# Shared-expert phase of the mixture moved into hardware loops with credited semaphores; routing groups, scatter start and expert weight loads rearranged

A Trainium2 kernel in raw Bass, reviewed for correctness before it was run.

## The reference

~~~python
import numpy as np
import jax
import jax.numpy as jnp
def _softmax(x, axis=-1):
    return jax.nn.softmax(x, axis=axis)
def _gelu(x):
    return jax.nn.gelu(x, approximate=True)
def _silu(x):
    return jax.nn.silu(x)
def _sigmoid(x):
    return jax.nn.sigmoid(x)
def _layernorm(x, axis=-1, eps=1e-05):
    m = jnp.mean(x, axis=axis, keepdims=True)
    v = jnp.var(x, axis=axis, keepdims=True)
    return (x - m) / jnp.sqrt(v + eps)
def _scatter_add(tgt, idx, src, axis=0):
    return tgt.at[idx].add(src)
def _segment_sum(src, seg, n):
    return jax.ops.segment_sum(src, seg, n)
kernel_name = 'mk_adaln_d1_jaxref_r8_049148'
def setup_inputs(seed: int=0):
    np.random.seed(seed)
    _w = jnp.asarray
    def _L0_attn_setup():
        import jax, jax.numpy as jnp
        import numpy as np
        H = 16
        NOPE = 64
        ROPE = 64
        QK = NOPE + ROPE
        VD = 128
        QR = 682
        KVR = 32
        D = 256
        THETA = 128000.0
        EPS = 1e-06
        def rmsnorm(x, w):
            var = jnp.mean(jnp.square(x.astype(jnp.float32)), axis=-1, keepdims=True)
            return (x * jax.lax.rsqrt(var + EPS)).astype(x.dtype) * w
        def _pair_permute(t):
            b, h, s, d = t.shape
            return t.reshape(b, h, s, d // 2, 2).swapaxes(-1, -2).reshape(b, h, s, d)
        def _rotate_half(t):
            t1, t2 = jnp.split(t, 2, axis=-1)
            return jnp.concatenate([-t2, t1], axis=-1)
        def _rope(q_pe, k_pe, seq_len):
            inv_freq = 1.0 / THETA ** (jnp.arange(0, ROPE, 2, dtype=jnp.float32) / ROPE)
            pos = jnp.arange(seq_len, dtype=jnp.float32)
            freqs = pos[:, None] * inv_freq[None, :]
            emb = jnp.concatenate([freqs, freqs], axis=-1)
            cos = jnp.cos(emb)[None, None]
            sin = jnp.sin(emb)[None, None]
            q_pe = _pair_permute(q_pe)
            k_pe = _pair_permute(k_pe)
            q_pe = q_pe * cos + _rotate_half(q_pe) * sin
            k_pe = k_pe * cos + _rotate_half(k_pe) * sin
            return (q_pe, k_pe)
        key = jax.random.key(seed)
        ks = jax.random.split(key, 8)
        s = 0.02
        return {'x': jax.random.normal(ks[0], (2, 256, D), dtype=jnp.float32), 'q_a_w': jax.random.normal(ks[1], (QR, D), dtype=jnp.float32) * s, 'q_a_ln': jnp.ones((QR,), dtype=jnp.float32), 'q_b_w': jax.random.normal(ks[2], (H * QK, QR), dtype=jnp.float32) * s, 'kv_a_w': jax.random.normal(ks[3], (KVR + ROPE, D), dtype=jnp.float32) * s, 'kv_a_ln': jnp.ones((KVR,), dtype=jnp.float32), 'kv_b_w': jax.random.normal(ks[4], (H * (NOPE + VD), KVR), dtype=jnp.float32) * s, 'o_w': jax.random.normal(ks[5], (D, H * VD), dtype=jnp.float32) * s}
    _L0_attn_in = _L0_attn_setup()
    def _L0_ffn_setup():
        import jax, jax.numpy as jnp
        import numpy as np
        NUM_EXPERTS = 32
        TOP_K = 6
        N_GROUPS = 4
        N_LIMITED_GROUPS = 2
        key = jax.random.key(seed)
        ks = jax.random.split(key, 8)
        H, M = (256, 176)
        SH = 2 * M
        s = 0.02
        return {'hidden_states': jax.random.normal(ks[0], (4, 256, H), jnp.float32), 'gate_w': jax.random.normal(ks[1], (H, NUM_EXPERTS), jnp.float32) * s, 'w_gate': jax.random.normal(ks[2], (NUM_EXPERTS, H, M), jnp.float32) * s, 'w_up': jax.random.normal(ks[3], (NUM_EXPERTS, H, M), jnp.float32) * s, 'w_down': jax.random.normal(ks[4], (NUM_EXPERTS, M, H), jnp.float32) * s, 'sw_gate': jax.random.normal(ks[5], (H, SH), jnp.float32) * s, 'sw_up': jax.random.normal(ks[6], (H, SH), jnp.float32) * s, 'sw_down': jax.random.normal(ks[7], (SH, H), jnp.float32) * s}
    _L0_ffn_in = _L0_ffn_setup()
    _L0_c = _w((lambda *s: np.random.randn(*s).astype(np.float32) * 0.05)(1, 256))
    _L0_wmod = _w((lambda *s: np.random.randn(*s).astype(np.float32) * 0.05)(256, 6 * 256) * 256 ** (-0.5))
    _d = {'L0_attn_x': _L0_attn_in['x'], 'L0_attn_q_a_w': _L0_attn_in['q_a_w'], 'L0_attn_q_a_ln': _L0_attn_in['q_a_ln'], 'L0_attn_q_b_w': _L0_attn_in['q_b_w'], 'L0_attn_kv_a_w': _L0_attn_in['kv_a_w'], 'L0_attn_kv_a_ln': _L0_attn_in['kv_a_ln'], 'L0_attn_kv_b_w': _L0_attn_in['kv_b_w'], 'L0_attn_o_w': _L0_attn_in['o_w'], 'L0_ffn_gate_w': _L0_ffn_in['gate_w'], 'L0_ffn_w_gate': _L0_ffn_in['w_gate'], 'L0_ffn_w_up': _L0_ffn_in['w_up'], 'L0_ffn_w_down': _L0_ffn_in['w_down'], 'L0_ffn_sw_gate': _L0_ffn_in['sw_gate'], 'L0_ffn_sw_up': _L0_ffn_in['sw_up'], 'L0_ffn_sw_down': _L0_ffn_in['sw_down'], 'L0_c': _L0_c, 'L0_wmod': _L0_wmod}
    _x0 = _d['L0_attn_x']
    _d['L0_attn_x'] = jax.random.normal(jax.random.fold_in(jax.random.key(seed), 1), (1, 2048, 256), dtype=_x0.dtype)
    del _x0
    return _d
def reference(L0_attn_x, L0_attn_q_a_w, L0_attn_q_a_ln, L0_attn_q_b_w, L0_attn_kv_a_w, L0_attn_kv_a_ln, L0_attn_kv_b_w, L0_attn_o_w, L0_ffn_gate_w, L0_ffn_w_gate, L0_ffn_w_up, L0_ffn_w_down, L0_ffn_sw_gate, L0_ffn_sw_up, L0_ffn_sw_down, L0_c, L0_wmod):
    def _L0_attn_ref(x, q_a_w, q_a_ln, q_b_w, kv_a_w, kv_a_ln, kv_b_w, o_w):
        import jax, jax.numpy as jnp
        import numpy as np
        H = 16
        NOPE = 64
        ROPE = 64
        QK = NOPE + ROPE
        VD = 128
        QR = 682
        KVR = 32
        D = 256
        THETA = 128000.0
        EPS = 1e-06
        def rmsnorm(x, w):
            var = jnp.mean(jnp.square(x.astype(jnp.float32)), axis=-1, keepdims=True)
            return (x * jax.lax.rsqrt(var + EPS)).astype(x.dtype) * w
        def _pair_permute(t):
            b, h, s, d = t.shape
            return t.reshape(b, h, s, d // 2, 2).swapaxes(-1, -2).reshape(b, h, s, d)
        def _rotate_half(t):
            t1, t2 = jnp.split(t, 2, axis=-1)
            return jnp.concatenate([-t2, t1], axis=-1)
        def _rope(q_pe, k_pe, seq_len):
            inv_freq = 1.0 / THETA ** (jnp.arange(0, ROPE, 2, dtype=jnp.float32) / ROPE)
            pos = jnp.arange(seq_len, dtype=jnp.float32)
            freqs = pos[:, None] * inv_freq[None, :]
            emb = jnp.concatenate([freqs, freqs], axis=-1)
            cos = jnp.cos(emb)[None, None]
            sin = jnp.sin(emb)[None, None]
            q_pe = _pair_permute(q_pe)
            k_pe = _pair_permute(k_pe)
            q_pe = q_pe * cos + _rotate_half(q_pe) * sin
            k_pe = k_pe * cos + _rotate_half(k_pe) * sin
            return (q_pe, k_pe)
        B, S, _ = x.shape
        q = rmsnorm(x @ q_a_w.T, q_a_ln) @ q_b_w.T
        q = q.reshape(B, S, H, QK).transpose(0, 2, 1, 3)
        q_nope, q_pe = (q[..., :NOPE], q[..., NOPE:])
        ckv = x @ kv_a_w.T
        c, k_pe = (ckv[..., :KVR], ckv[..., KVR:])
        k_pe = k_pe[:, None, :, :]
        kv = rmsnorm(c, kv_a_ln) @ kv_b_w.T
        kv = kv.reshape(B, S, H, NOPE + VD).transpose(0, 2, 1, 3)
        k_nope, v = (kv[..., :NOPE], kv[..., NOPE:])
        q_pe, k_pe = _rope(q_pe, k_pe, S)
        query = jnp.concatenate([q_nope, q_pe], axis=-1)
        key = jnp.concatenate([k_nope, jnp.broadcast_to(k_pe, (B, H, S, ROPE))], axis=-1)
        scale = 1.0 / jnp.sqrt(jnp.float32(QK))
        scores = jnp.einsum('bhsd,bhtd->bhst', query, key) * scale
        attn = jax.nn.softmax(scores.astype(jnp.float32), axis=-1).astype(query.dtype)
        out = jnp.einsum('bhst,bhtd->bhsd', attn, v)
        out = out.transpose(0, 2, 1, 3).reshape(B, S, H * VD)
        return out @ o_w.T
    def _L0_ffn_ref(hidden_states, gate_w, w_gate, w_up, w_down, sw_gate, sw_up, sw_down):
        import jax, jax.numpy as jnp
        import numpy as np
        NUM_EXPERTS = 32
        TOP_K = 6
        N_GROUPS = 4
        N_LIMITED_GROUPS = 2
        B, S, H = hidden_states.shape
        E, K = (NUM_EXPERTS, TOP_K)
        x = hidden_states.reshape(-1, H)
        T = x.shape[0]
        scores = jax.nn.sigmoid(x @ gate_w)
        original_scores = scores
        epg = E // N_GROUPS
        sg = scores.reshape(T, N_GROUPS, epg)
        group_scores = jnp.max(sg, axis=-1)
        _, top_groups = jax.lax.top_k(group_scores, N_LIMITED_GROUPS)
        mask = jnp.ones((T, N_GROUPS), dtype=bool)
        mask = mask.at[jnp.arange(T)[:, None], top_groups].set(False)
        sg = jnp.where(mask[:, :, None], -jnp.inf, sg)
        masked_scores = sg.reshape(T, E)
        _, selected_experts = jax.lax.top_k(masked_scores, K)
        weights = jnp.take_along_axis(original_scores, selected_experts, axis=-1)
        weights = weights / jnp.sum(weights, axis=-1, keepdims=True)
        sel_flat = selected_experts.ravel()
        x_exp = jnp.repeat(x, K, axis=0)
        sort_idx = jnp.argsort(sel_flat)
        xs = x_exp[sort_idx]
        group_sizes = jnp.bincount(sel_flat, length=E).astype(jnp.int32)
        g = jax.lax.ragged_dot(xs, w_gate, group_sizes)
        u = jax.lax.ragged_dot(xs, w_up, group_sizes)
        d = jax.lax.ragged_dot(jax.nn.silu(g) * u, w_down, group_sizes)
        unsort_idx = jnp.argsort(sort_idx)
        out = d[unsort_idx].reshape(T, K, H)
        expert_out = jnp.sum(out * weights[..., None], axis=1)
        shared = jax.nn.silu(x @ sw_gate) * (x @ sw_up) @ sw_down
        return (expert_out + shared).reshape(B, S, H)
    x = L0_attn_x
    mod = (_silu(L0_c) @ L0_wmod).reshape(L0_c.shape[0], 6, 1, -1)
    sa, ca, ga, sb, cb, gb = (mod[:, 0], mod[:, 1], mod[:, 2], mod[:, 3], mod[:, 4], mod[:, 5])
    ga = (2 * (ga >= 0) - 1) * jnp.maximum(jnp.abs(ga), 0.25)
    gb = (2 * (gb >= 0) - 1) * jnp.maximum(jnp.abs(gb), 0.25)
    h = _layernorm(x, axis=-1) * (1 + ca) + sa
    x = x + ga * _L0_attn_ref(h, L0_attn_q_a_w, L0_attn_q_a_ln, L0_attn_q_b_w, L0_attn_kv_a_w, L0_attn_kv_a_ln, L0_attn_kv_b_w, L0_attn_o_w)
    h = _layernorm(x, axis=-1) * (1 + cb) + sb
    x = x + gb * _L0_ffn_ref(h, L0_ffn_gate_w, L0_ffn_w_gate, L0_ffn_w_up, L0_ffn_w_down, L0_ffn_sw_gate, L0_ffn_sw_up, L0_ffn_sw_down)
    return x
_drawn_inputs = setup_inputs
def setup_inputs(seed=0):
    import zlib
    import numpy as np
    out = dict(_drawn_inputs(seed))
    spreads = {'L0_attn_q_a_ln': (1.0, 0.6), 'L0_attn_kv_a_ln': (1.0, 0.6)}
    factors = {'L0_attn_q_a_w': 8.0,
     'L0_attn_q_b_w': 8.0,
     'L0_attn_kv_a_w': 8.0,
     'L0_attn_kv_b_w': 8.0,
     'L0_attn_o_w': 8.0,
     'L0_ffn_gate_w': 8.0,
     'L0_ffn_w_gate': 8.0,
     'L0_ffn_w_up': 8.0,
     'L0_ffn_w_down': 8.0,
     'L0_ffn_sw_gate': 8.0,
     'L0_ffn_sw_up': 8.0,
     'L0_ffn_sw_down': 8.0,
     'L0_c': 8.0,
     'L0_wmod': 8.0}
    for name, (base, spread) in spreads.items():
        noise = np.random.default_rng([zlib.crc32(name.encode()), seed]).standard_normal(out[name].shape)
        drawn = base * np.exp(spread * noise) if base else spread * noise
        out[name] = jnp.asarray(drawn.astype(out[name].dtype))
    for name, factor in factors.items():
        out[name] = (out[name] * factor).astype(out[name].dtype)
    return out
~~~

## The kernel before

This version passed the check below.

Parts that the change does not touch are left out, as marked.

~~~python
from contextlib import ExitStack
import numpy as np
import concourse.bass as bass
from concourse import mybir
F32 = mybir.dt.float32
F32R = mybir.dt.float32r
F16 = mybir.dt.float16
I32 = mybir.dt.int32
U32 = mybir.dt.uint32
ALU = mybir.AluOpType
ACT = mybir.ActivationFunctionType
AX = mybir.AxisListType
ds = bass.ds
P = 128
S = 2048
D = 256
T = S // P
DK = D // P
H = 16
ROPE = 64
HALF = ROPE // 2
C = 32
QK = 128
V = 128
KA = ROPE + C
KS = KA + 1
QR = 682
RT = -(-QR // P)
RL = QR - (RT - 1) * P
HC = H * C
QC = 512
E = 32
TOPK = 6
GROUPS = 4
EPG = E // GROUPS
M = 176
MH = M // 2
RW = D + 1 + TOPK
WIN = DK * 2 * M
WOUT = 2 * D
SLOT_TILES = S * TOPK // P + E
STEPS_V = 4 * 4 + 2
MX = 2 * T
SCALE = float(1.0 / np.sqrt(np.float32(QK)))
STEPS = 32
P_SCALE = 2.0 ** 14
C_SCALE = 16.0
CP = 64
NB = 8
# ... lines 50 to 62 left out
def program(nc, a, out):
    top = ExitStack()
    with top:
        def sb(stack, name, cols, dt=F32, parts=P):
            return stack.enter_context(nc.sbuf_tensor(name, [parts, cols], dt))
# ... lines 68 to 75 left out
        slots_dram = nc.dram_tensor("expert_rows", [E * S + 4 * P, RW], F32, kind="Internal").ap()
        ranked_dram = nc.dram_tensor("ranked_out", [SLOT_TILES * P + TOPK * S, D], F32, kind="Internal").ap()
# ... lines 78 to 90 left out
def mods_and_weights(nc, a, x, ident, ones, mod, wov, hT, weff, c_hi, c_lo, cosq, sinq, k_hi, k_lo, cbar):
    st = ExitStack()
    with st:
        def sb(name, cols, dt=F32):
            return st.enter_context(nc.sbuf_tensor(name, [P, cols], dt))
        def pb(name, banks=1):
            return st.enter_context(nc.psum_tensor(name, [P, 512 * banks], F32))
        def sem(name):
            return st.enter_context(nc.semaphore(name))
# ... lines 100 to 168 left out
        NLW = 9
# ... lines 170 to 215 left out
        def _(act):
# ... lines 217 to 220 left out
            def keep_turned(n, u):
                act.wait_ge(ht_mm, n + 3)
                act.wait_ge(kv_mm, n + 1)
                act.copy(hTb[:, u * D:(u + 1) * D], pt[u][:, 0:D]).then_inc(ht_ready, 1)
                act.copy(hT[:, :].rearrange("p (k s) -> p k s", k=DK)[:, :, ds(n * P, P)],
                         pt[u][:, 0:D].rearrange("p (k s) -> p k s", k=DK)).then_inc(ht_ready, 1)
# ... lines 227 to 466 left out
def attention(nc, hT, weff, c_hi, c_lo, cosq, sinq, k_hi, k_lo, ident, a, routing, slots_dram, cbar):
    st = ExitStack()
    with st:
        def sb(name, cols, dt=F32):
            return st.enter_context(nc.sbuf_tensor(name, [P, cols], dt))
        def pb(name, cols=QC):
            return st.enter_context(nc.psum_tensor(name, [P, cols], F32))
        def sem(name):
            return st.enter_context(nc.semaphore(name))
# ... lines 476 to 557 left out
        def _(act):
            w3 = weff[:, :].rearrange("p (k n) -> p k n", k=DK)
            def copy_wq(h):
                act.copy(wq[:, :].rearrange("p (k n) -> p k n", k=DK), w3[:, :, ds(h * KA, KA)]).then_inc(wq_ready, 1)
            def head(h, more=True):
                for s in range(STEPS):
# ... lines 564 to 580 left out
        def _(v):
# ... lines 582 to 595 left out
            def maximum(n, m):
                v.wait_ge(max_mm, MX * m + n + 1)
                v.tensor_reduce(maxes[:, n:n + 1], p_m[n % 2][:, :], AX.X, ALU.max).then_inc(max_used, 1)
                if n == MX - 1:
                    v.wait_ge(max_used, MX * m + MX + 2)
# ... lines 601 to 658 left out
        def _(pe):
# ... lines 660 to 683 left out
            def turn(m, use):
# ... lines 685 to 688 left out
                last.then_inc(x_mm, 1)
            def scores(part, kt, m, half, rows_use):
                if part == 0:
                    if kt == 0:
# ... lines 693 to 701 left out
            def weigh(kt, m):
# ... lines 703 to 705 left out
                for part, (cc, pp) in enumerate(((c_hi, prob_hi[kt % NB]), (c_lo, prob_hi[kt % NB]),
                                                 (c_hi, prob_lo[kt % NB]))):
                    for j in range(2):
                        last = pe.matmul(p_o[j * CP:(j + 1) * CP, :], cc[:, kt * CP:(kt + 1) * CP],
                                         pp[:, j * QC:(j + 1) * QC], start=(kt == 0 and part == 0),
                                         stop=(kt == 15 and part == 2))
                last.then_inc(o_mm, 1)
            def half_head(h, half, first=False, more=True, after=True):
                m = 2 * h + half
                for g in range(4):
                    at = plan(g, first, more, after)
                    for slot in range(12):
                        kt, part = 4 * g + 2 + slot // 3, slot % 3
                        if kt < 16:
                            scores(part, kt, m, half, None)
                        elif more:
                            scores(part, kt - 16, m + 1, 1 - half, x_use(m, ("row", 1)))
                        for what in at[slot]:
                            kind, c = what
                            if kind == "max":
                                maximum(c, m + 1, 1 - half)
                            elif kind == "turn":
# ... lines 728 to 743 left out
            for kt in range(2):
                for part in range(3):
                    scores(part, kt, 0, 0, 3)
            project(0, 0, 1, 4)
            half_head(0, 0, first=True)
            half_head(0, 1)
            with nc.Fori(1, H - 1, engines=[pe.engine], hint_back_edge=True) as h:
                half_head(h, 0)
                half_head(h, 1)
# ... lines 753 to 755 left out
def ffn(nc, a, x, ident, mod, wov, cbar, routing, slots_dram, ranked_dram, out):
    outer = ExitStack()
    with outer:
        weight = outer.enter_context(nc.sbuf_tensor("weight", [P, T * 8], F32))
        mixture(nc, a, x, ident, mod, wov, cbar, routing, weight, slots_dram, ranked_dram)
        combine(nc, x, weight, ranked_dram, out)
def mixture(nc, a, x, ident, mod, wov, cbar, routing, weight, slots_dram, ranked_dram):
    st = ExitStack()
    with st:
        def sb(name, cols, dt=F32, parts=P):
            return st.enter_context(nc.sbuf_tensor(name, [parts, cols], dt))
        def pb(name):
            return st.enter_context(nc.psum_tensor(name, [P, 512], F32))
        def sem(name):
            return st.enter_context(nc.semaphore(name))
        U = 8
        UNITS = 2 * T
        PADG = 16
        PADE = E + 8
        GROUP = ((0, 2), (2, 8), (8, 16))
        gate, lower, limits, numbers, tokens, own, regions = routing
        ones = sb("ones2", P)
        chosen_before = [regions] + [sb(f"chosen_before{n}", E) for n in range(len(GROUP))]
        ws = [sb("ws0", WIN + WOUT), sb("ws1", WIN + WOUT)]
        ctb = [sb("ctb0", HC), sb("ctb1", HC)]
        stats = sb("stats2", T * 6)
        mv = sb("mv2", T * 2)
        rstd = sb("rstd2", T)
        mcol = sb("mcol", 2 * DK)
        hall = sb("hall", T * RW)
        h2T = sb("h2T", T * D)
        sc = sb("sc", T * E)
        tmp = sb("tmp", T * E)
# ... lines 789 to 814 left out
        rows = [sb(f"rows{n}", RW) for n in range(U)]
        w = [sb(f"w{n}", WIN + WOUT) for n in range(U)]
        later = sb("later", TOPK)
        count = sb("count", 2)
        dest = [sb(f"dest{n}", 1, U32) for n in range(U)]
        rT = [sb("rT0", D), sb("rT1", D)]
        ex = [sb("ex0", M), sb("ex1", M)]
        hid = [sb("hid0", M), sb("hid1", M)]
        hidT = [sb("hidT0", 2 * P, parts=MH), sb("hidT1", 2 * P, parts=MH)]
        y = [sb(f"y{n}", D) for n in range(U)]
        bank = [pb(f"bank{n}") for n in range(8)]
        p_ct = p_g = bank[0:2]
        p_y = bank[2:4]
        p_t = p_h = bank[4:6]
        p_l, p_pos = bank[6], bank[7]
# ... lines 830 to 845 left out
        l_mm = sem("l_mm3")
        sc_ready = sem("sc_ready3")
        chosen_ready = sem("chosen_ready3")
        before_ready = sem("before_ready3")
        pos_mm = sem("pos_mm3")
        cnt_mm = sem("cnt_mm3")
        spread_ready = sem("spread_ready3")
        spread_mm = sem("spread_mm3")
        tables = sem("tables3")
        slots_ready = sem("slots_ready3")
        scattered = sem("scattered3")
        folded = sem("folded3")
        sg_mm = sem("sg_mm3")
        s_silued = sem("s_silued3")
        s_hid = sem("s_hid3")
        sh_mm = sem("sh_mm3")
        sh_used = sem("sh_used3")
        sd_mm = sem("sd_mm3")
        s_added = sem("s_added3")
        row_ld = [sem(f"row_ld{n}") for n in range(U)]
        w_ld = [sem(f"w_ld{n}") for n in range(U)]
        r_mm = sem("r_mm")
        r_used = sem("r_used")
        g_mm = sem("g_mm")
        silued = sem("silued")
        hid_ready = sem("hid_ready")
        h_mm = sem("h_mm")
        h_used = sem("h_used")
        y_mm = sem("y_mm4")
        y_ready = sem("y_ready")
        issued = sem("issued")
        ranked = [sem(f"ranked{n}") for n in range(U)]
        block = st.enter_context(nc.Block())
        END = len(GROUP) - 1
        CREDIT = {r_mm: U, r_used: 2, g_mm: 2, hid_ready: 2, h_mm: 2, h_used: 2, y_mm: U, y_ready: 2}
        t3 = lambda z, n=E: z[:, :].rearrange("p (t n) -> p t n", n=n)
        @block.sync
        def _(sp):
            for s, n in CREDIT.items():
                sp.sem_inc(s, n)
            for n in range(2):
                sp.dma_start(ws[n][:, :], a["experts"][E + n, :, :]).then_inc(ld_ws, 16)
            def load_weights(i, u):
                e = sp.value_load(tile_expert[0:1, ds(i + u, 1)], min_val=0, max_val=E - 1)
                sp.wait_ge(y_mm, i + u + 1)
                sp.dma_start(w[u][:, :], a["experts"][ds(e, 1), :, :].rearrange("a p n -> (a p) n")).then_inc(w_ld[u], 16)
            def load_rows(i, u, first=False):
                r = sp.value_load(tile_row[0:1, ds(i + u, 1)], min_val=0, max_val=E * S)
                if not first:
                    sp.wait_ge(y_ready, i + u - U + 3)
                sp.dma_start(rows[u][:, :], slots_dram[ds(r, P), :]).then_inc(row_ld[u], 16)
            sp.wait_ge(tables, 2)
            for u in range(U):
                load_weights(0, u)
            sp.wait_ge(scattered, 16 * TOPK * T)
            for u in range(U):
                load_rows(0, u, first=True)
            with sp.Fori(1, SLOT_TILES // U) as trip_no:
                i = trip_no * U
                for u in range(U):
# ... lines 906 to 908 left out
        def _(gp):
# ... lines 910 to 912 left out
            step(gp.memset(gpad[:, :].rearrange("p (t n) -> p t n", t=T)[:, :, 8:PADG], 2.0))
            step(gp.memset(gkey[:, :], 2.0))
            step(gp.memset(ekey[:, :], 2.0))
            gp.memset(epad[:, :].rearrange("p (t n) -> p t n", t=T)[:, :, E:PADE], 2.0).then_inc(pads, 1)
            gp.wait_ge(pads, 1)
            gp.tensor_copy(t3(hall, RW)[:, :, D], tokens[:, :]).then_inc(pads, 1)
            gp.wait_ge(pads, 2)
            gp.wait_ge(ld_ws, 32)
            for n in range(2):
                down = ws[n][0:MH, WIN:WIN + WOUT].rearrange("p (k d) -> p k d", k=2)
                gate_b = mod[0:MH, 5 * D:6 * D].rearrange("p (k d) -> p k d", k=1).to_broadcast([MH, 2, D])
                gp.tensor_tensor(down, down, gate_b, ALU.mult).then_inc(folded, 1)
            for g, (first, last) in enumerate(GROUP):
                gp.wait_ge(slots_ready, g + 1)
                for t in range(first, last):
                    for j in range(TOPK):
                        gp.indirect_dma_start(
                            out=slots_dram[0:E * S, :],
                            out_offset=bass.IndirectOffsetOnAxis(ap=slot[:, t * 8 + j:t * 8 + j + 1], axis=0),
                            in_=hall[:, t * RW:(t + 1) * RW], in_offset=None).then_inc(scattered, 16)
            with gp.Fori(0, SLOT_TILES // U) as trip_no:
                for u in range(U):
                    gp.wait_ge(y_ready, trip_no * U + u + 3)
                    gp.sem_inc(issued, 1)
                    gp.indirect_dma_start(
# ... lines 938 to 942 left out
        def _(act):
            def copy_turned(t):
                act.wait_ge(ct_mm, t + 1)
                if t >= 2:
                    act.wait_ge(att_mm, t - 1)
                act.copy(ctb[t % 2][:, :], p_ct[t % 2][:, :]).then_inc(ct_ready, 1)
            def modulate(dst, src, done):
                for k in range(DK):
# ... lines 951 to 956 left out
            for t in range(T + 2):
                if 1 <= t <= T:
                    act.wait_ge(t_mm, t)
                    modulate(h2T[:, (t - 1) * D:t * D], p_t[(t - 1) % 2], t_ready)
                if t + 2 < T:
                    copy_turned(t + 2)
                if t < T:
                    act.wait_ge(var_ready, t + 1)
                    act.activation(rstd[:, t:t + 1], rstd[:, t:t + 1], ACT.Sqrt).then_inc(root_ready, 1)
                for g, (first, last) in enumerate(GROUP):
                    if last + 1 == t:
                        cols = slice(first * E, last * E)
                        act.wait_ge(l_mm, last)
                        act.activation(sc[:, cols], p_l[:, cols], ACT.Exp, scale=-1.0).then_inc(sc_ready, 1)
            act.preload_act_table(ACT.Silu)
            def shared_silu(n):
                act.wait_ge(sg_mm, n + 1)
                if n >= 2:
                    act.wait_ge(s_hid, n - 1)
                act.activation(ex[n % 2][:, :], p_g[n % 2][:, 0:M], ACT.Silu).then_inc(s_silued, 1)
            def shared_hidden(n):
                act.wait_ge(sh_mm, n + 1)
                if n >= 2:
                    act.wait_ge(sd_mm, n - 1)
                act.copy(hidT[n % 2][:, :], p_h[n % 2][0:MH, 0:2 * P]).then_inc(sh_used, 1)
            for n in range(2):
                shared_silu(n)
            for n in range(UNITS):
                shared_hidden(n)
                if n + 2 < UNITS:
                    shared_silu(n + 2)
            def copy_rows(n, u):
                act.wait_ge(r_mm, n + U + 1)
                act.wait_ge(g_mm, n + 1)
                modulate(rT[u % 2], p_r[u % 2], r_used)
            def silu_gate(n, u):
                act.wait_ge(g_mm, n + 3)
                act.wait_ge(hid_ready, n + 1)
                act.activation(ex[u % 2][:, :], p_g[u % 2][:, 0:M], ACT.Silu).then_inc(silued, 1)
            def copy_hidden(n, u):
                act.wait_ge(h_mm, n + 3)
                act.wait_ge(y_mm, n + U - 1)
                act.copy(hidT[u % 2][:, :], p_h[u % 2][0:MH, 0:2 * P]).then_inc(h_used, 1)
            def trip(n, u, left=U):
                copy_hidden(n, u)
# ... lines 1002 to 1006 left out
            for n in range(2):
                silu_gate(n, n)
                copy_rows(n + 1, n + 1)
            with act.Fori(0, (SLOT_TILES - U) // U) as trip_no:
                i = trip_no * U
                for u in range(U):
# ... lines 1013 to 1016 left out
        def _(v):
            step = Chain(v, vec)
            def token_tile(t):
                xt = x[:, t * D:(t + 1) * D]
                v.wait_ge(att_mm, t + 1)
                v.tensor_tensor(xt, p_y[t % 2][:, 0:D], xt, ALU.add).then_inc(x_used, 1)
                v.wait_ge(x_used, t + 1)
                step(v.bn_stats(stats[:, t * 6:(t + 1) * 6], xt))
                step(v.bn_aggr(mv[:, t * 2:(t + 1) * 2], stats[:, t * 6:(t + 1) * 6]))
                v.tensor_scalar(rstd[:, t:t + 1], mv[:, t * 2 + 1:t * 2 + 2], 1e-5, None, ALU.add).then_inc(var_ready, 1)
            def normalize(t):
                xt = x[:, t * D:(t + 1) * D]
                v.wait_ge(root_ready, t + 1)
                step(v.reciprocal(rstd[:, t:t + 1], rstd[:, t:t + 1]))
                v.tensor_scalar(hall[:, t * RW:t * RW + D], xt, mv[:, t * 2:t * 2 + 1], rstd[:, t:t + 1],
                                ALU.subtract, ALU.mult).then_inc(h_ready, 1)
            by_group = lambda z, n: z.rearrange("p (t g n) -> p t g n", t=n, g=GROUPS)
            def scores(g):
                first, last = GROUP[g]
                n = last - first
                cols = slice(first * E, last * E)
                v.wait_ge(sc_ready, g + 1)
                step(v.tensor_scalar(sc[:, cols], sc[:, cols], 1.0, None, ALU.add))
                step(v.reciprocal(sc[:, cols], sc[:, cols]))
                step(v.tensor_reduce(t3(gpad, PADG)[:, first:last, 0:GROUPS], by_group(sc[:, cols], n), AX.X, ALU.max))
            def best_groups(g):
                first, last = GROUP[g]
                tiles = range(first, last)
                for t in tiles:
                    done = v.max(gtop[:, t * 8:(t + 1) * 8], gpad[:, t * PADG:t * PADG + 8])
                step(done)
                step(v.tensor_copy(t3(gkey, 8)[:, first:last, 0:2], t3(gtop, 8)[:, first:last, 0:2]))
# ... lines 1049 to 1051 left out
                step(done)
            def inside_groups(g):
                first, last = GROUP[g]
                n = last - first
# ... lines 1056 to 1063 left out
                step(v.tensor_tensor(inside, by_group(tmp[:, cols], n), wide(gpen), ALU.add))
            def best_experts(g):
                first, last = GROUP[g]
                tiles = range(first, last)
# ... lines 1068 to 1077 left out
                v.wait_ge(chosen_ready, g + 1)
            def count_group(g):
                first, last = GROUP[g]
                n = last - first
# ... lines 1082 to 1085 left out
                v.wait_ge(before_ready, g + 1)
            def choose(g):
                scores(g)
                best_groups(g)
                inside_groups(g)
                best_experts(g)
            def place(g):
                first, last = GROUP[g]
                cols = slice(first * E, last * E)
# ... lines 1095 to 1097 left out
                for t in range(first, last):
                    done = v.max(vtop[:, t * 8:(t + 1) * 8], val[:, t * E:(t + 1) * E])
                step(done)
                top = t3(vtop, 8)[:, first:last, 0:TOPK]
                step(v.tensor_scalar(t3(hall, RW)[:, first:last, D + 1:RW], top, -1.0, None, ALU.add))
                v.tensor_scalar(t3(slot, 8)[:, first:last, 0:TOPK], top, -1.0, None, ALU.add).then_inc(slots_ready, 1)
            def tile_table():
                v.wait_ge(cnt_mm, 1)
                step(v.tensor_tensor(tmp[:, :].rearrange("p (e n) -> p e n", n=T),
# ... lines 1107 to 1117 left out
                step(v.tensor_tensor(texp[:, :], texp[:, :], src[:, :], ALU.mult))
                step(v.tensor_reduce(tcol[:, 1:2], texp[:, :], AX.X, ALU.max))
                step(v.tensor_tensor(tcol[:, 2:3], numbers[:, 0:1], tcol[:, 1:2], ALU.subtract))
                step(v.tensor_scalar(tcol[:, 2:3], tcol[:, 2:3], float(P), None, ALU.mult))
# ... lines 1122 to 1126 left out
                v.tensor_scalar(spread[:, P:2 * P], ident[:, :], tcol[:, 3:4], None, ALU.mult).then_inc(spread_ready, 1)
            def keep_table():
                v.wait_ge(spread_mm, 1)
                step(v.tensor_scalar(own_slot[:, :], p_l[:, 0:P], numbers[:, 0:1], None, ALU.add))
                v.tensor_copy(tile_row[0:1, :], p_l[0:1, 0:P]).then_inc(tables, 1)
                v.tensor_copy(tile_expert[0:1, :], p_l[0:1, P:2 * P]).then_inc(tables, 1)
            def weigh_tokens(j):
                if j < 0:
                    step(v.tensor_tensor(wn[:, :], sc[:, :], chosen[:, :], ALU.mult))
# ... lines 1136 to 1143 left out
            v.wait_ge(col_mm, 1)
            v.tensor_copy(mcol[:, :], p_y[0][:, :].rearrange("p (n c) -> p n c", n=4)[:, :, 0]).then_inc(col_ready, 1)
            v.wait_ge(pads, 1)
            for t in range(T + 1):
                if t >= 1:
                    normalize(t - 1)
                if t < T:
                    token_tile(t)
                for g in range(len(GROUP) - 1):
                    if t == GROUP[g][1] + 1:
                        choose(g)
                        count_group(g)
                    if t == GROUP[g][1] + 2:
                        place(g)
            def shared_hid(n):
                v.wait_ge(s_silued, n + 1)
                if n >= 2:
                    v.wait_ge(sh_mm, n - 1)
                v.tensor_tensor(hid[n % 2][:, :], ex[n % 2][:, :], p_g[n % 2][:, M:2 * M], ALU.mult).then_inc(s_hid, 1)
            for n in range(2):
                shared_hid(n)
            for n in range(UNITS):
                if n + 2 < UNITS:
                    shared_hid(n + 2)
                if n == 0:
                    scores(END)
                if n == 1:
                    best_groups(END)
                if n == 2:
                    inside_groups(END)
                if n == 3:
                    best_experts(END)
                if n == 4:
                    count_group(END)
                if n == 5:
                    place(END)
                if n == 7:
                    tile_table()
                if n == 10:
                    keep_table()
                if n % 2 == 1:
                    t = n // 2
                    v.wait_ge(sd_mm, n + 1)
                    v.tensor_tensor(x[:, t * D:(t + 1) * D], p_y[t % 2][:, 0:D], x[:, t * D:(t + 1) * D],
                                    ALU.add).then_inc(s_added, 1)
                if n % 2 == 0 and 12 <= n < 12 + 2 * (TOPK + 1):
                    weigh_tokens((n - 14) // 2)
            def silu(n, u):
                up = p_g[u % 2][:, M:2 * M]
                v.wait_ge(silued, n + 1)
                v.wait_ge(h_mm, n + 1)
                v.tensor_tensor(hid[u % 2][:, :], ex[u % 2][:, :], up, ALU.mult).then_inc(hid_ready, 1)
            def address(i, u, again):
                if again:
                    v.wait_ge(ranked[u], i * (16 // U))
                v.wait_ge(row_ld[u], i * (16 // U) + 16)
                step(v.tensor_scalar(later[:, :], rows[u][:, D + 1:RW], own_slot[:, ds(i + u, 1)], None, ALU.is_gt))
                step(v.tensor_reduce(count[:, 0:1], later[:, :], AX.X, ALU.add))
                step(v.scalar_tensor_tensor(out=count[:, 1:2], in0=count[:, 0:1], scalar=float(S), in1=rows[u][:, D:D + 1],
                                            op0=ALU.mult, op1=ALU.add))
                v.tensor_tensor(dest[u][:, :], count[:, 1:2], own[:, ds(i + u, 1)], ALU.max)
            def copy_routed(i, u):
                v.wait_ge(y_mm, i + u + U + 1)
                v.tensor_tensor(y[u][:, :], p_y[u % 2][:, 0:D], mod[:, 5 * D:6 * D], ALU.mult).then_inc(y_ready, 1)
            def routed_tiles(i, again=True, left=U + 2):
                for u in range(U):
# ... lines 1210 to 1216 left out
            start = step.now
            with v.Fori(1, SLOT_TILES // U - 1) as trip_no:
                step.before, step.now = start + (trip_no - 1) * 3 * U, 0
                routed_tiles(trip_no * U)
# ... lines 1221 to 1224 left out
        def _(pe):
# ... lines 1226 to 1232 left out
            def project(t):
# ... lines 1234 to 1236 left out
                for g in range(4):
                    last = pe.matmul(p_y[t % 2][:, 0:D], ctb[t % 2][:, g * P:(g + 1) * P], wov[:, g * D:(g + 1) * D],
                                     start=(g == 0), stop=(g == 3))
                last.then_inc(att_mm, 1)
# ... lines 1241 to 1248 left out
            def logits(t):
                pe.wait_ge(t_ready, t + 1)
                for g in range(1, len(GROUP)):
                    if t == GROUP[g][0]:
                        pe.wait_ge(sc_ready, g)
                for k in range(DK):
                    last = pe.matmul(p_l[:, t * E:(t + 1) * E], h2T[:, t * D + k * P:t * D + (k + 1) * P],
                                     gate[:, k * E:(k + 1) * E], start=(k == 0), stop=(k == DK - 1))
                last.then_inc(l_mm, 1)
            def positions(g):
                first, last = GROUP[g]
                n = last - first
                pe.wait_ge(pads, 1)
# ... lines 1262 to 1272 left out
                pe.matmul(p_pos[:, first * E:last * E].rearrange("p (t e) -> p t e", e=E), ones[:, :],
                          wide(chosen_before[g][:, :], n), start=False, stop=True,
                          skip_group_check=True).then_inc(pos_mm, 1)
            def count_chosen():
                pe.wait_ge(before_ready, len(GROUP))
                pe.wait_ge(sc_ready, len(GROUP))
                pe.matmul(p_l[:, 0:E], ones[:, :], chosen_before[len(GROUP)][:, :], start=True,
                          stop=True).then_inc(cnt_mm, 1)
            def spread_table():
                pe.wait_ge(spread_ready, 1)
                pe.matmul(p_l[:, 0:2 * P], ones[:, :], spread[:, :], start=True, stop=True).then_inc(spread_mm, 1)
            for n, part in enumerate((4, 4, 3, 3)):
                c = part * D + n % 2 * P
                last = pe.transpose(p_y[0][:, n * P:(n + 1) * P], mod[:, c:c + P], ident[:, :])
            last.then_inc(col_mm, 1)
            for t in range(2):
                turn_att(t)
            pe.wait_ge(col_ready, 1)
            for t in range(T + 2):
                if t < T:
                    project(t)
                if t >= 2:
                    logits(t - 2)
                if 1 <= t <= T:
                    turn_h(t - 1)
                if t + 2 < T:
                    turn_att(t + 2)
                for g in range(len(GROUP) - 1):
                    if t == GROUP[g][1] + 2:
                        positions(g)
            def shared_gate(n):
                t = n // 2
                if n >= 2:
                    pe.wait_ge(s_hid, n - 1)
                for k in range(DK):
                    last = pe.matmul(p_g[n % 2][:, 0:2 * M], h2T[:, t * D + k * P:t * D + (k + 1) * P],
                                     ws[n % 2][:, k * 2 * M:(k + 1) * 2 * M], start=(k == 0), stop=(k == DK - 1))
                last.then_inc(sg_mm, 1)
            def shared_turn(n):
                pe.wait_ge(s_hid, n + 1)
                if n >= 2:
                    pe.wait_ge(sh_used, n - 1)
                for k in range(2):
                    last = pe.transpose(p_h[n % 2][0:MH, k * P:(k + 1) * P], hid[n % 2][:, k * MH:(k + 1) * MH], ident[:, :])
                last.then_inc(sh_mm, 1)
            def shared_down(n):
                t = n // 2
                pe.wait_ge(sh_used, n + 1)
                if n % 2 == 0 and t >= 2:
                    pe.wait_ge(s_added, t - 1)
                for k in range(2):
                    last = pe.matmul(p_y[t % 2][:, 0:D], hidT[n % 2][:, k * P:(k + 1) * P],
                                     ws[n % 2][0:MH, WIN + k * D:WIN + (k + 1) * D], start=(n % 2 == 0 and k == 0),
                                     stop=(n % 2 == 1 and k == 1))
                last.then_inc(sd_mm, 1)
            pe.wait_ge(ld_ws, 32)
            pe.wait_ge(folded, 2)
            for n in range(2):
                shared_gate(n)
            pe.wait_ge(x_used, T)
            for n in range(UNITS):
                shared_turn(n)
                if n + 2 < UNITS:
                    shared_gate(n + 2)
                shared_down(n)
                if n == 4:
                    positions(END)
                if n == 5:
                    count_chosen()
                if n == 9:
                    spread_table()
            def turn_rows(n, u, ring):
                pe.wait_ge(row_ld[u % U], ring)
                pe.wait_ge(r_used, n + 1)
                for k in range(DK):
                    last = pe.transpose(p_r[u % 2][:, k * P:(k + 1) * P], rows[u % U][:, k * P:(k + 1) * P], ident[:, :])
                last.then_inc(r_mm, 1)
            def gate_up(n, u, ring):
                pe.wait_ge(r_used, n + 3)
                pe.wait_ge(w_ld[u % U], ring)
                pe.wait_ge(hid_ready, n + 1)
                for k in range(DK):
                    last = pe.matmul(p_g[u % 2][:, 0:2 * M], rT[u % 2][:, k * P:(k + 1) * P],
                                     w[u % U][:, k * 2 * M:(k + 1) * 2 * M], start=(k == 0), stop=(k == DK - 1))
                last.then_inc(g_mm, 1)
            def turn_hidden(n, u):
                pe.wait_ge(hid_ready, n + 3)
                pe.wait_ge(h_used, n + 1)
                for k in range(2):
                    last = pe.transpose(p_h[u % 2][0:MH, k * P:(k + 1) * P], hid[u % 2][:, k * MH:(k + 1) * MH], ident[:, :])
                last.then_inc(h_mm, 1)
            def down(n, u):
                pe.wait_ge(h_used, n + 3)
                pe.wait_ge(y_ready, n + 1)
                for k in range(2):
                    last = pe.matmul(p_y[u % 2][:, 0:D], hidT[u % 2][:, k * P:(k + 1) * P],
                                     w[u % U][0:MH, WIN + k * D:WIN + (k + 1) * D], start=(k == 0), stop=(k == 1))
                last.then_inc(y_mm, 1)
            def trip(i, u, ring, left=U):
                n = i + u
                turn_hidden(n, u)
                if left >= 3:
                    turn_rows(n + 3, u + 3, ring + (16 if u + 3 >= U else 0))
                if left >= 2:
                    gate_up(n + 2, u + 2, ring + (16 if u + 2 >= U else 0))
                down(n, u)
            pe.wait_ge(tables, 2)
            pe.wait_ge(s_added, T)
            turn_rows(0, 0, 16)
            for n in range(2):
                gate_up(n, n, 16)
                turn_rows(n + 1, n + 1, 16)
            with pe.Fori(0, (SLOT_TILES - U) // U) as trip_no:
                i = trip_no * U
                for u in range(U):
                    trip(i, u, i * (16 // U) + 16)
            for u in range(U):
                trip(SLOT_TILES - U, u, 16 * (SLOT_TILES // U), U - 1 - u)
def combine(nc, x, weight, ranked_dram, out):
    st = ExitStack()
    with st:
        def sb(name, cols, dt=F32):
            return st.enter_context(nc.sbuf_tensor(name, [P, cols], dt))
        def sem(name):
            return st.enter_context(nc.semaphore(name))
        B = 8
        got = [sb(f"got{n}", TOPK * D) for n in range(B)]
        loaded = [sem(f"loaded{n}") for n in range(B)]
        done = [sem(f"done5{n}") for n in range(B)]
# ... lines 1402 to 1406 left out
        def _(sp):
            ranks = ranked_dram[SLOT_TILES * P:SLOT_TILES * P + TOPK * S, :].rearrange("(j t p) d -> t p j d", j=TOPK, p=P)
            for t in range(T):
                if t >= B:
                    sp.wait_ge(done[t % B], 1)
                sp.dma_start(got[t % B][:, :].rearrange("p (j d) -> p j d", j=TOPK), ranks[t, :, :, :]).then_inc(loaded[t % B], 16)
        @block.scalar
        def _(act):
# ... lines 1415 to 1419 left out
        def _(v):
            step = Chain(v, vec)
            for t in ours:
                xt = x[:, t * D:(t + 1) * D]
                v.wait_ge(loaded[t % B], 16 * (t // B + 1))
                for j in range(TOPK):
                    sum_j = v.scalar_tensor_tensor(out=xt, in0=got[t % B][:, j * D:(j + 1) * D],
                                                   scalar=weight[:, t * 8 + j:t * 8 + j + 1], in1=xt, op0=ALU.mult, op1=ALU.add)
                    if j < TOPK - 1:
                        step(sum_j)
                sum_j.then_inc(done[t % B], 1)
def kernel(**inputs):
    import concourse.bacc as bacc
    from concourse.bass_utils import run_bass_kernel_spmd
    given = {n: np.asarray(v) for n, v in inputs.items()}
# ... lines 1435 to 1480 left out
    for name, array in arrays.items():
        array = np.ascontiguousarray(array)
        feed[f"in_{name}"] = array
        aps[name] = nc.dram_tensor(f"in_{name}", array.shape, mybir.dt.from_np(array.dtype), kind="ExternalInput").ap()
    out = nc.dram_tensor("out", [S, D], F32, kind="ExternalOutput").ap()
# ... lines 1486 to 1489 left out
~~~

## The change

The 32 unrolled shared-expert units become a loop of four trips of eight units on the scalar, vector and tensor engines, which shrinks the code. Credits on the handshake semaphores let every trip use the same wait formulas. Because the tensor engine now takes its stationary operand from a fixed buffer, the scalar engine first copies each tile of `h2T` into `rT`. Routing is regrouped to 6, 6 and 4 tiles and its last group runs before the loop, the scatters wait for the final scores, and each expert load is split so that only the rows of the down weights that are read get fetched.

~~~diff
--- before.py
+++ after.py
@@ -768,12 +768,13 @@
             return st.enter_context(nc.psum_tensor(name, [P, 512], F32))
         def sem(name):
             return st.enter_context(nc.semaphore(name))
         U = 8
-        UNITS = 2 * T
+        ST = 4
+        UNITS = 2 * ST
         PADG = 16
         PADE = E + 8
-        GROUP = ((0, 2), (2, 8), (8, 16))
+        GROUP = ((0, 6), (6, 12), (12, 16))
         gate, lower, limits, numbers, tokens, own, regions = routing
         ones = sb("ones2", P)
         chosen_before = [regions] + [sb(f"chosen_before{n}", E) for n in range(len(GROUP))]
         ws = [sb("ws0", WIN + WOUT), sb("ws1", WIN + WOUT)]
@@ -854,8 +855,9 @@
         tables = sem("tables3")
         slots_ready = sem("slots_ready3")
         scattered = sem("scattered3")
         folded = sem("folded3")
+        rc_ready = sem("rc_ready3")
         sg_mm = sem("sg_mm3")
         s_silued = sem("s_silued3")
         s_hid = sem("s_hid3")
         sh_mm = sem("sh_mm3")
@@ -876,9 +878,9 @@
         issued = sem("issued")
         ranked = [sem(f"ranked{n}") for n in range(U)]
         block = st.enter_context(nc.Block())
         END = len(GROUP) - 1
-        CREDIT = {r_mm: U, r_used: 2, g_mm: 2, hid_ready: 2, h_mm: 2, h_used: 2, y_mm: U, y_ready: 2}
+        CREDIT = {rc_ready: 2, sg_mm: 2, s_hid: 2, sh_mm: 2, sh_used: 2, sd_mm: 2, s_added: 2, r_mm: U, r_used: 2, g_mm: 2, hid_ready: 2, h_mm: 2, h_used: 2, y_mm: U, y_ready: 2}
         t3 = lambda z, n=E: z[:, :].rearrange("p (t n) -> p t n", n=n)
         @block.sync
         def _(sp):
             for s, n in CREDIT.items():
@@ -887,9 +889,11 @@
                 sp.dma_start(ws[n][:, :], a["experts"][E + n, :, :]).then_inc(ld_ws, 16)
             def load_weights(i, u):
                 e = sp.value_load(tile_expert[0:1, ds(i + u, 1)], min_val=0, max_val=E - 1)
                 sp.wait_ge(y_mm, i + u + 1)
-                sp.dma_start(w[u][:, :], a["experts"][ds(e, 1), :, :].rearrange("a p n -> (a p) n")).then_inc(w_ld[u], 16)
+                mine = a["experts"][ds(e, 1), :, :].rearrange("a p n -> (a p) n")
+                sp.dma_start(w[u][:, 0:WIN], mine[:, 0:WIN]).then_inc(w_ld[u], 16)
+                sp.dma_start(w[u][0:MH, WIN:WIN + WOUT], mine[0:MH, WIN:WIN + WOUT]).then_inc(w_ld[u], 16)
             def load_rows(i, u, first=False):
                 r = sp.value_load(tile_row[0:1, ds(i + u, 1)], min_val=0, max_val=E * S)
                 if not first:
                     sp.wait_ge(y_ready, i + u - U + 3)
@@ -921,8 +925,9 @@
             for n in range(2):
                 down = ws[n][0:MH, WIN:WIN + WOUT].rearrange("p (k d) -> p k d", k=2)
                 gate_b = mod[0:MH, 5 * D:6 * D].rearrange("p (k d) -> p k d", k=1).to_broadcast([MH, 2, D])
                 gp.tensor_tensor(down, down, gate_b, ALU.mult).then_inc(folded, 1)
+            gp.wait_ge(sc_ready, len(GROUP))
             for g, (first, last) in enumerate(GROUP):
                 gp.wait_ge(slots_ready, g + 1)
                 for t in range(first, last):
                     for j in range(TOPK):
@@ -968,24 +973,30 @@
                         cols = slice(first * E, last * E)
                         act.wait_ge(l_mm, last)
                         act.activation(sc[:, cols], p_l[:, cols], ACT.Exp, scale=-1.0).then_inc(sc_ready, 1)
             act.preload_act_table(ACT.Silu)
-            def shared_silu(n):
-                act.wait_ge(sg_mm, n + 1)
-                if n >= 2:
-                    act.wait_ge(s_hid, n - 1)
+            def copy_h(q, tl):
+                act.wait_ge(sg_mm, q * UNITS + 2 * max(tl - 2, -1) + 4)
+                act.copy(rT[tl % 2][:, :], h2T[:, ds((q * ST + tl) * D, D)]).then_inc(rc_ready, 1)
+            def shared_silu(q, n):
+                act.wait_ge(sg_mm, q * UNITS + n + 3)
+                act.wait_ge(s_hid, q * UNITS + n + 1)
                 act.activation(ex[n % 2][:, :], p_g[n % 2][:, 0:M], ACT.Silu).then_inc(s_silued, 1)
-            def shared_hidden(n):
-                act.wait_ge(sh_mm, n + 1)
-                if n >= 2:
-                    act.wait_ge(sd_mm, n - 1)
+            def shared_hidden(q, n):
+                act.wait_ge(sh_mm, q * UNITS + n + 3)
+                act.wait_ge(sd_mm, q * UNITS + n + 1)
                 act.copy(hidT[n % 2][:, :], p_h[n % 2][0:MH, 0:2 * P]).then_inc(sh_used, 1)
-            for n in range(2):
-                shared_silu(n)
-            for n in range(UNITS):
-                shared_hidden(n)
-                if n + 2 < UNITS:
-                    shared_silu(n + 2)
+            with act.Fori(0, T // ST) as q:
+                for n in range(2):
+                    copy_h(q, n)
+                for n in range(2):
+                    shared_silu(q, n)
+                for n in range(UNITS):
+                    shared_hidden(q, n)
+                    if n % 2 == 0 and n // 2 + 2 < ST:
+                        copy_h(q, n // 2 + 2)
+                    if n + 2 < UNITS:
+                        shared_silu(q, n + 2)
             def copy_rows(n, u):
                 act.wait_ge(r_mm, n + U + 1)
                 act.wait_ge(g_mm, n + 1)
                 modulate(rT[u % 2], p_r[u % 2], r_used)
@@ -1154,41 +1165,29 @@
                         choose(g)
                         count_group(g)
                     if t == GROUP[g][1] + 2:
                         place(g)
-            def shared_hid(n):
-                v.wait_ge(s_silued, n + 1)
-                if n >= 2:
-                    v.wait_ge(sh_mm, n - 1)
+            choose(END)
+            count_group(END)
+            place(END)
+            tile_table()
+            keep_table()
+            def shared_hid(q, n):
+                v.wait_ge(s_silued, q * UNITS + n + 1)
+                v.wait_ge(sh_mm, q * UNITS + n + 1)
                 v.tensor_tensor(hid[n % 2][:, :], ex[n % 2][:, :], p_g[n % 2][:, M:2 * M], ALU.mult).then_inc(s_hid, 1)
-            for n in range(2):
-                shared_hid(n)
-            for n in range(UNITS):
-                if n + 2 < UNITS:
-                    shared_hid(n + 2)
-                if n == 0:
-                    scores(END)
-                if n == 1:
-                    best_groups(END)
-                if n == 2:
-                    inside_groups(END)
-                if n == 3:
-                    best_experts(END)
-                if n == 4:
-                    count_group(END)
-                if n == 5:
-                    place(END)
-                if n == 7:
-                    tile_table()
-                if n == 10:
-                    keep_table()
-                if n % 2 == 1:
-                    t = n // 2
-                    v.wait_ge(sd_mm, n + 1)
-                    v.tensor_tensor(x[:, t * D:(t + 1) * D], p_y[t % 2][:, 0:D], x[:, t * D:(t + 1) * D],
-                                    ALU.add).then_inc(s_added, 1)
-                if n % 2 == 0 and 12 <= n < 12 + 2 * (TOPK + 1):
-                    weigh_tokens((n - 14) // 2)
+            with v.Fori(0, T // ST) as q:
+                for n in range(2):
+                    shared_hid(q, n)
+                for n in range(UNITS):
+                    if n + 2 < UNITS:
+                        shared_hid(q, n + 2)
+                    if n % 2 == 1:
+                        xt = x[:, ds((q * ST + n // 2) * D, D)]
+                        v.wait_ge(sd_mm, q * UNITS + n + 3)
+                        v.tensor_tensor(xt, p_y[n // 2 % 2][:, 0:D], xt, ALU.add).then_inc(s_added, 1)
+            for j in range(-1, TOPK):
+                weigh_tokens(j)
             def silu(n, u):
                 up = p_g[u % 2][:, M:2 * M]
                 v.wait_ge(silued, n + 1)
                 v.wait_ge(h_mm, n + 1)
@@ -1299,58 +1298,52 @@
                     turn_att(t + 2)
                 for g in range(len(GROUP) - 1):
                     if t == GROUP[g][1] + 2:
                         positions(g)
-            def shared_gate(n):
-                t = n // 2
-                if n >= 2:
-                    pe.wait_ge(s_hid, n - 1)
+            def shared_gate(q, n):
+                pe.wait_ge(rc_ready, q * ST + n // 2 + 3)
+                pe.wait_ge(s_hid, q * UNITS + n + 1)
                 for k in range(DK):
-                    last = pe.matmul(p_g[n % 2][:, 0:2 * M], h2T[:, t * D + k * P:t * D + (k + 1) * P],
+                    last = pe.matmul(p_g[n % 2][:, 0:2 * M], rT[n // 2 % 2][:, k * P:(k + 1) * P],
                                      ws[n % 2][:, k * 2 * M:(k + 1) * 2 * M], start=(k == 0), stop=(k == DK - 1))
                 last.then_inc(sg_mm, 1)
-            def shared_turn(n):
-                pe.wait_ge(s_hid, n + 1)
-                if n >= 2:
-                    pe.wait_ge(sh_used, n - 1)
+            def shared_turn(q, n):
+                pe.wait_ge(s_hid, q * UNITS + n + 3)
+                pe.wait_ge(sh_used, q * UNITS + n + 1)
                 for k in range(2):
                     last = pe.transpose(p_h[n % 2][0:MH, k * P:(k + 1) * P], hid[n % 2][:, k * MH:(k + 1) * MH], ident[:, :])
                 last.then_inc(sh_mm, 1)
-            def shared_down(n):
-                t = n // 2
-                pe.wait_ge(sh_used, n + 1)
-                if n % 2 == 0 and t >= 2:
-                    pe.wait_ge(s_added, t - 1)
+            def shared_down(q, n):
+                pe.wait_ge(sh_used, q * UNITS + n + 3)
+                pe.wait_ge(s_added, q * ST + n // 2 + 1)
                 for k in range(2):
-                    last = pe.matmul(p_y[t % 2][:, 0:D], hidT[n % 2][:, k * P:(k + 1) * P],
+                    last = pe.matmul(p_y[n // 2 % 2][:, 0:D], hidT[n % 2][:, k * P:(k + 1) * P],
                                      ws[n % 2][0:MH, WIN + k * D:WIN + (k + 1) * D], start=(n % 2 == 0 and k == 0),
                                      stop=(n % 2 == 1 and k == 1))
                 last.then_inc(sd_mm, 1)
+            positions(END)
+            count_chosen()
+            spread_table()
             pe.wait_ge(ld_ws, 32)
             pe.wait_ge(folded, 2)
-            for n in range(2):
-                shared_gate(n)
             pe.wait_ge(x_used, T)
-            for n in range(UNITS):
-                shared_turn(n)
-                if n + 2 < UNITS:
-                    shared_gate(n + 2)
-                shared_down(n)
-                if n == 4:
-                    positions(END)
-                if n == 5:
-                    count_chosen()
-                if n == 9:
-                    spread_table()
+            with pe.Fori(0, T // ST) as q:
+                for n in range(2):
+                    shared_gate(q, n)
+                for n in range(UNITS):
+                    shared_turn(q, n)
+                    if n + 2 < UNITS:
+                        shared_gate(q, n + 2)
+                    shared_down(q, n)
             def turn_rows(n, u, ring):
                 pe.wait_ge(row_ld[u % U], ring)
                 pe.wait_ge(r_used, n + 1)
                 for k in range(DK):
                     last = pe.transpose(p_r[u % 2][:, k * P:(k + 1) * P], rows[u % U][:, k * P:(k + 1) * P], ident[:, :])
                 last.then_inc(r_mm, 1)
             def gate_up(n, u, ring):
                 pe.wait_ge(r_used, n + 3)
-                pe.wait_ge(w_ld[u % U], ring)
+                pe.wait_ge(w_ld[u % U], 2 * ring)
                 pe.wait_ge(hid_ready, n + 1)
                 for k in range(DK):
                     last = pe.matmul(p_g[u % 2][:, 0:2 * M], rT[u % 2][:, k * P:(k + 1) * P],
                                      w[u % U][:, k * 2 * M:(k + 1) * 2 * M], start=(k == 0), stop=(k == DK - 1))
@@ -1376,9 +1369,9 @@
                 if left >= 2:
                     gate_up(n + 2, u + 2, ring + (16 if u + 2 >= U else 0))
                 down(n, u)
             pe.wait_ge(tables, 2)
-            pe.wait_ge(s_added, T)
+            pe.wait_ge(s_added, T + 2)
             turn_rows(0, 0, 16)
             for n in range(2):
                 gate_up(n, n, 16)
                 turn_rows(n + 1, n + 1, 16)
~~~

## The check

The check is the build for the chip, then a run in the instruction-level simulator with its race detector on. The run must end, and the outputs must be finite and agree with the reference within bounds. The ways it can end:

A. it passes
B. a data race: two accesses to the same memory (SBUF, PSUM or DRAM) that nothing orders, a PSUM bank conflict among them
C. a semaphore race: a wait that different increments can meet, or an increment or clear that is not ordered with a wait and can change what the wait sees
D. deadlock or hang: instructions wait on each other for ever, whether the build finds the cycle, the simulator stops, or the run times out
E. NaN or inf turns up in an output or on the way
F. wrong values: finite, but they differ from the reference by more than the check allows
G. a read of memory that was never written or still holds another tile's data, or an access out of bounds
H. the build refuses the kernel: no space, an operand or instruction that the hardware rules do not allow, or a check of the builder such as low-precision accumulation
I. the chip stops the program with an error

## The review, before the run

**Staging buffer `rT` (new).** The scalar engine writes it in `copy_h` and the tensor engine reads it in `shared_gate`.
- Reuse is guarded by `sg_mm >= q*UNITS + 2*max(tl-2,-1) + 4`, with a credit of 2. For tl=0 and 1 this needs 8q gates, so all earlier trips. For tl=2 it needs 8q+2 and for tl=3 it needs 8q+4. Each covers the last two readers of that slot.
- The read waits `rc_ready >= q*ST + n//2 + 3`, which is credit 2 plus the copy of that very tile.
- Afterwards `copy_rows` reuses `rT`. By then the scalar engine has waited for `sg_mm` 34, which is every gate.

**`h2T` written and read on the scalar engine.** This is a same-engine read after write, so it needs a semaphore path. Before the loop the scalar engine waits `l_mm` 16 for the last group at t=17. Each `logits(t)` waits `t_ready >= t+1`. All 16 tiles have therefore landed before the first `copy_h`.

**Counts with credit 2.**
- `shared_gate` waits `s_hid` q·8+n+1, so hid(n-2) is done and `p_g[n%2]` is free.
- `shared_silu` needs gate n and hid(n-2).
- `shared_turn` needs hid n and hidden(n-2). `shared_hidden` needs turn n and down(n-2).
- `shared_down` needs hidden n and the addition of tile t-2.
- The addition waits `sd_mm` q·8+n+3, so both downs of its tile are finished.
- `s_added` ends at 16+2, and the later wait was changed to `T + 2`.

**Credits against increments.** The sync engine adds all credits before its `ws` loads. The tensor engine waits `ld_ws` 32, so its increments follow every credit. The scalar engine's first wait, `sg_mm >= 2`, can only be met by the credit. `rc_ready` is credited before `sg_mm` in the dict, so the scalar engine's own increments of it follow its credit. The vector engine's increments follow through `s_silued`.

**Deadlock.** The tensor engine runs gate0, gate1, turn0, gate2, down0, turn1, gate3 and so on. gate4 needs `copy_h(2)`, issued after hidden(0). gate6 needs `copy_h(3)`, issued after hidden(2) with four gates already complete. Across trips, `copy_h(q+1,0)` needs only past gates. Before the loop, positions, counts and table spread pair with choose, place, `tile_table` and `keep_table`. None of these waits on shared work, and the scalar engine takes no part after its last exp.

**Groups.** Ends 6 and 12 give choose at t=7 and 13, and place and positions at t=8 and 14, all inside the loops. `logits(6)` and `logits(12)` wait `sc_ready` 1 and 2, which keeps the tensor engine out of bank `p_l` while it is read. At t=7 the scalar engine needs `var_ready` 8 and `l_mm` 6, and both come from work ahead of any block. Bank `p_pos` is not rewritten until a later choose, which follows the previous place.

**Banks carried over.** `p_ct`, `p_t` and `p_y` share banks with `p_g`, `p_h` and the shared output. `ct_ready`, `t_ready` and `x_used` (T) close these. Since ST is even, `n // 2 % 2` is the tile parity. Each `p_y` group from start to stop stays alone in its bank.

**Weights.** The two DMAs add 32 per use and the wait is `2 * ring`. The next load of a slot waits `y_mm`, so rounds cannot mix. `down` reads only rows 0:MH, which are loaded. The rest of that block stays unwritten and unread.

**Scatters.** The new `sc_ready` wait on gpsimd depends on nothing gpsimd still owes.

**Vector order.** `weigh_tokens` still covers j = -1 to 5 after `keep_table`. No `step` occurs inside the new vector loop, so the chain count stays static.

**Numerics.** `rT` is an exact fp32 copy with the same block layout, and the summation order is unchanged.

**Least trust.** The least certain place is the slice of the dynamic `mine` access pattern, together with the intermediate -2 in the `copy_h` wait at q=0. Both look like ordinary affine expressions. Hidden lines that use `UNITS` or the newly credited semaphores are a smaller doubt.

Chances: A 86, B 3, C 3, D 2, E 0.5, F 2, G 1, H 2, I 0.5.

Forecast: A

## The result

The version passed the check. It also gave the right result on a Trainium2 chip.

## Which parts matter

Each of these was run through the same check:

- the change without its part at lines 880 to 891 (from `CREDIT = {r_mm: U, r_used: 2, g_mm: 2, hid_ready: 2, h_mm: 2, h_used: `) of the kernel before: deadlocked ("DeadlockException: Deadlock detected! / simulate(): machine quiescent with 5 timeline(s) still parked — deadlock: /   core 0 I-5691: parked on SemWait { wait: SyncWait { sync_type: semaphore, id: 210, ant_name: Some("y_ready"), wait_mode: sem_ge_reg, wait_value: None, wait_reg: Some("Pool_tmp_5688") }, receive_overhead_ns: 8 }")
- the change without its part at lines 925 to 987 (from `for g, (first, last) in enumerate(GROUP):`) of the kernel before: deadlocked ("DeadlockException: Deadlock detected! / simulate(): machine quiescent with 5 timeline(s) still parked — deadlock: /   core 0 I-5777: parked on SemWait { wait: SyncWait { sync_type: semaphore, id: 210, ant_name: Some("y_ready"), wait_mode: sem_ge_reg, wait_value: None, wait_reg: Some("Pool_tmp_5774") }, receive_overhead_ns: 8 }")

## Why

The check passed, and the result on the chip was right. The reasons below come from the printed code. Only two runs with a part left out test any of them.

**Credits and the first handshake.** Scalar and tensor engines meet at the loop's start.
- On the scalar engine, `copy_h(0, 0)` waits `sg_mm >= 2`, since `2 * max(tl - 2, -1) + 4` is 2. Its increment of `rc_ready` comes after that wait.
- On the tensor engine, `shared_gate(0, 0)` waits `rc_ready >= 3` and `s_hid >= 1`. Its increment of `sg_mm` comes after those waits.

The new `CREDIT` entries break this ring: `sg_mm` starts at 2, so the first copy runs, and 2 plus one copy makes 3.

The run without lines 880 to 891 removed these credits and deadlocked. The printed line shows only the Pool engine on `y_ready`. `copy_routed` raises that semaphore later on the vector engine, so this waiter is downstream. The run also put back the single weight DMA, whose 16 per use cannot meet `2 * ring`. By code order the missing credits stop the engines first.

**Producer of the staging buffer.** The run without lines 925 to 987 removed `copy_h` and the gpsimd wait together, and put back the old scalar loop over `UNITS`, now 8, units. `rc_ready` then stays at its credit of 2, and `shared_gate(0, 0)` needs 3. Only the missing copy explains that stop, so whether the gpsimd wait is needed was not run.

**Reuse of `rT`.** Less the credit, `copy_h` needs 8q, 8q, 8q+2 and 8q+4 finished gates for tl = 0 to 3. The previous readers of those slots end at gates 8q-2, 8q, 8q+2 and 8q+4. The `shared_silu` waits that come earlier on the same engine already cover as many gates (units 7 of the trip before, 1 and 3), so these waits repeat what the scalar engine's program order gives.

**Credits against own increments.** The `max(..., -1)` makes the first wait 2 rather than 0. The scalar engine's first `rc_ready` increment therefore follows the `sg_mm` credit, and the dict places the `rc_ready` credit earlier. The tensor engine's shared-phase increments follow `ld_ws` 32, whose loads the sync engine issues after all credits.

**Banks `p_y`.** `shared_down` waits `s_added, q * ST + n // 2 + 1`, so the addition two tiles back is done. The bank is `n // 2 % 2`. This is the global tile parity because `ST` is even. With an odd `ST` the bank would no longer be that parity, and the wait for two tiles back would not by itself cover the bank's last user (not run).

**Routing groups.** The vector loop is `range(T + 1)` and places a group at its end plus 2, here t = 8 and 14. A second group ending at 15 would ask for t = 17 and never be placed (not run). `logits(6)` and `logits(12)` wait `sc_ready` 1 and 2, which keeps `p_l` single-user.

**Split weight load.** Two DMAs give 32 per use, and the wait is `2 * ring`. `sp.wait_ge(y_mm, i + u + 1)`, with its credit of 8, holds the next load of a slot until its last `down` is done. Increments of a later round cannot fill the count. `down` reads only rows `0:MH`, which are loaded.

**Not settled.** No single guard was removed alone. Whether `s_added` at `T + 2` is strictly needed, and whether the partial weight load works apart from the credits, was not run.

## On a chip

Here the chip run gave the right result, which is one observation and not a bound on timing. The DMA page of the Trainium skill says that a transfer's engines raise its semaphore separately and that two transfers sharing one can fill each other's count, so a wait is safe on a chip only at the full total. The code waits for the full `2 * ring` with no later load of that slot in flight.

## The review in hindsight

The forecast was right. The deciding step was the credit argument: "The scalar engine's first wait, `sg_mm >= 2`, can only be met by the credit." The run without the `CREDIT` part deadlocked, which agrees with it.

The claim that the read waits "credit 2 plus the copy of that very tile" fits the second deadlock, where no copy was ever made.

The review counted each reuse with its credit removed and followed the engines over the trip edge, rather than matching the formulas by sight. On the split load it said that "rounds cannot mix" because of `y_mm`; that also answers the hazard of two transfers on one semaphore.

The place it trusted least, the slice of `mine`, built and ran. No real flaw shows.

## What to carry to other kernels

When an unrolled handshake becomes a loop with credits, find the first wait on every engine and check that credits or earlier work can meet at least one of them, so that the ring can start; the run without the credit part, which also put back the single weight load, deadlocked. When a staging copy is added before a consumer, check that its producer raises the new semaphore past the credit; the run without the copies also deadlocked. When one load becomes two on the same semaphore, wait for the full sum and hold back the next load until its buffer is released, since the DMA page says that smaller counts do not tell which bytes have landed.
